# A change to a kernel

A Trainium2 kernel in Tile. Each change is traced through the code before it is run; then its result is given, and at the end why.

## The reference

~~~python
import numpy as np
import jax
import jax.numpy as jnp
def _softmax(x, axis=-1):
    return jax.nn.softmax(x, axis=axis)
def _gelu(x):
    return jax.nn.gelu(x, approximate=True)
def _silu(x):
    return jax.nn.silu(x)
def _sigmoid(x):
    return jax.nn.sigmoid(x)
def _layernorm(x, axis=-1, eps=1e-05):
    m = jnp.mean(x, axis=axis, keepdims=True)
    v = jnp.var(x, axis=axis, keepdims=True)
    return (x - m) / jnp.sqrt(v + eps)
def _scatter_add(tgt, idx, src, axis=0):
    return tgt.at[idx].add(src)
def _segment_sum(src, seg, n):
    return jax.ops.segment_sum(src, seg, n)
kernel_name = 'mk_seq_preln_d1_jaxref_r8_61decb'
def setup_inputs(seed: int=0):
    np.random.seed(seed)
    _w = jnp.asarray
    def _L0_attn_setup():
        import jax, jax.numpy as jnp
        import numpy as np
        import math
        NH, NKV, D = (32, 8, 128)
        def _alibi_slopes(n):
            cp2 = 2 ** math.floor(math.log2(n))
            base = 2.0 ** (-8.0 / cp2)
            slopes = base ** np.arange(1, cp2 + 1, dtype=np.float32)
            if cp2 != n:
                extra_base = 2.0 ** (-4.0 / cp2)
                extra = extra_base ** np.arange(1, 1 + 2 * (n - cp2), 2, dtype=np.float32)
                slopes = np.concatenate([slopes, extra])
            return slopes.astype(np.float32)
        key = jax.random.key(seed)
        k1, k2, k3 = jax.random.split(key, 3)
        B, S, H = (4, 128, 512)
        qkv_out = NH * D + 2 * NKV * D
        return {'hidden_states': jax.random.normal(k1, (B, S, H), jnp.float32) * 0.02, 'w_qkv': jax.random.normal(k2, (H, qkv_out), jnp.float32) * 0.02, 'w_o': jax.random.normal(k3, (NH * D, H), jnp.float32) * 0.02}
    _L0_attn_in = _L0_attn_setup()
    def _L0_ffn_setup():
        import jax, jax.numpy as jnp
        import numpy as np
        IN_F = 512
        OUT_F = 512
        N_CLUSTERS = 64
        THRESHOLD = 0.01
        TEMPERATURE = 0.1
        BATCH, SEQ = (4, 256)
        key = jax.random.key(seed)
        k1, k2, k3, k4, k5 = jax.random.split(key, 5)
        s = 1.0 / np.sqrt(IN_F)
        return {'input': jax.random.normal(k1, (BATCH, SEQ, IN_F), dtype=jnp.float32), 'weight': jax.random.normal(k2, (OUT_F, IN_F), dtype=jnp.float32) * s, 'bias': jax.random.uniform(k3, (OUT_F,), dtype=jnp.float32, minval=-s, maxval=s), 'centroids': jax.random.normal(k4, (N_CLUSTERS, IN_F), dtype=jnp.float32) * s, 'assignments': jax.random.randint(k5, (OUT_F,), 0, N_CLUSTERS, dtype=jnp.int32)}
    _L0_ffn_in = _L0_ffn_setup()
    _d = {'L0_attn_hidden_states': _L0_attn_in['hidden_states'], 'L0_attn_w_qkv': _L0_attn_in['w_qkv'], 'L0_attn_w_o': _L0_attn_in['w_o'], 'L0_ffn_weight': _L0_ffn_in['weight'], 'L0_ffn_bias': _L0_ffn_in['bias'], 'L0_ffn_centroids': _L0_ffn_in['centroids'], 'L0_ffn_assignments': _L0_ffn_in['assignments']}
    _x0 = _d['L0_attn_hidden_states']
    _d['L0_attn_hidden_states'] = jax.random.normal(jax.random.fold_in(jax.random.key(seed), 1), (8, 256, 512), dtype=_x0.dtype)
    del _x0
    return _d
def reference(L0_attn_hidden_states, L0_attn_w_qkv, L0_attn_w_o, L0_ffn_weight, L0_ffn_bias, L0_ffn_centroids, L0_ffn_assignments):
    def _L0_attn_ref(hidden_states, w_qkv, w_o):
        import jax, jax.numpy as jnp
        import numpy as np
        import math
        NH, NKV, D = (32, 8, 128)
        def _alibi_slopes(n):
            cp2 = 2 ** math.floor(math.log2(n))
            base = 2.0 ** (-8.0 / cp2)
            slopes = base ** np.arange(1, cp2 + 1, dtype=np.float32)
            if cp2 != n:
                extra_base = 2.0 ** (-4.0 / cp2)
                extra = extra_base ** np.arange(1, 1 + 2 * (n - cp2), 2, dtype=np.float32)
                slopes = np.concatenate([slopes, extra])
            return slopes.astype(np.float32)
        B, S, H = hidden_states.shape
        G = NH // NKV
        scale = D ** (-0.5)
        qkv = hidden_states @ w_qkv
        q = qkv[..., :NH * D].reshape(B, S, NKV, G, D)
        k = qkv[..., NH * D:NH * D + NKV * D].reshape(B, S, NKV, D)
        v = qkv[..., NH * D + NKV * D:].reshape(B, S, NKV, D)
        scores = jnp.einsum('bqhgd,bkhd->bhgqk', q, k) * scale
        slopes = jnp.asarray(_alibi_slopes(NH)).reshape(NKV, G)
        pos = jnp.arange(S)
        rel = pos[:, None] - pos[None, :]
        sqrt_dist = jnp.sqrt(jnp.maximum(rel, 0).astype(jnp.float32))
        bias = -slopes[:, :, None, None] * sqrt_dist
        bias = jnp.where(rel[None, None] >= 0, bias, -jnp.inf)
        attn = jax.nn.softmax(scores + bias[None], axis=-1)
        out = jnp.einsum('bhgqk,bkhd->bqhgd', attn, v).reshape(B, S, NH * D)
        return out @ w_o
    def _L0_ffn_ref(input, weight, bias, centroids, assignments):
        import jax, jax.numpy as jnp
        import numpy as np
        IN_F = 512
        OUT_F = 512
        N_CLUSTERS = 64
        THRESHOLD = 0.01
        TEMPERATURE = 0.1
        BATCH, SEQ = (4, 256)
        shape = input.shape
        x = input.reshape(-1, shape[-1])
        dots = jax.nn.softmax(x @ centroids.T / TEMPERATURE, axis=-1)
        hits = dots > THRESHOLD
        query_sel = jnp.any(hits, axis=1)
        cluster_sel = jnp.any(hits, axis=0)
        row_sel = cluster_sel[assignments]
        dense = x @ weight.T + bias
        out = jnp.where(query_sel[:, None] & row_sel[None, :], dense, jnp.zeros((), dense.dtype))
        return out.reshape(*shape[:-1], -1)
    x = L0_attn_hidden_states
    x = x + _L0_attn_ref(_layernorm(x, axis=-1), L0_attn_w_qkv, L0_attn_w_o)
    x = x + _L0_ffn_ref(_layernorm(x, axis=-1), L0_ffn_weight, L0_ffn_bias, L0_ffn_centroids, L0_ffn_assignments)
    return x
_drawn_inputs = setup_inputs
def setup_inputs(seed=0):
    import zlib
    import numpy as np
    out = dict(_drawn_inputs(seed))
    spreads = {}
    factors = {'L0_ffn_bias': 3.354}
    for name, (base, spread) in spreads.items():
        noise = np.random.default_rng([zlib.crc32(name.encode()), seed]).standard_normal(out[name].shape)
        drawn = base * np.exp(spread * noise) if base else spread * noise
        out[name] = jnp.asarray(drawn.astype(out[name].dtype))
    for name, factor in factors.items():
        out[name] = (out[name] * factor).astype(out[name].dtype)
    return out
~~~

## The kernel

This version passes the check below. Parts that the changes do not touch are left out, as marked.

~~~python
import math
from contextlib import ExitStack
import numpy as np
import concourse.bass as bass
import concourse.bacc as bacc
import concourse.tile as tile
from concourse import mybir
from concourse.bass import ts
from concourse.bass_utils import run_bass_kernel_spmd
from concourse.masks import make_identity
from concourse._compat import with_exitstack
F32 = mybir.dt.float32
I32 = mybir.dt.int32
AF = mybir.ActivationFunctionType
ALU = mybir.AluOpType
AX = mybir.AxisListType
PSUM = bass.MemoryType.PSUM
B, S, H = 8, 256, 512
NH, NKV, D = 32, 8, 128
G = NH // NKV
NCL = 64
P = 128
NC_H = H // P
PT_TOK = 2 * S
NPAIR = B // 2
TPP = PT_TOK // P
NT = B * S // P
EPS = 1e-5
THRESHOLD = 0.01
TEMPERATURE = 0.1
MASKED = 3.0e38
X2_BUFS = 8
Q = P // 2
DQ = 5 * Q
def alibi_slopes(n):
    base = 2.0 ** (-8.0 / n)
    return [float(s) for s in base ** np.arange(1, n + 1, dtype=np.float32)]
def sqrt_distances():
    r = np.arange(P // 2)
    quarter = lambda *n: np.concatenate([r + i * (P // 2) for i in n])
    def block(k, q):
        k, q = k[:, None], q[None, :]
        return np.where(q >= k, np.sqrt(np.maximum(q - k, 0).astype(np.float32)), np.float32(MASKED))
    own = block(r, r)
    d = np.concatenate([block(quarter(0, 1), quarter(1, 3, 2)), np.concatenate([own, own]),
                        block(quarter(3, 2), quarter(3))], axis=1)
    return np.ascontiguousarray(d.astype(np.float32))
# ... lines 48 to 60 left out
):
    nc = tc.nc
    xf = x.flatten_outer_dims()
    of = out.flatten_outer_dims()
    slopes = alibi_slopes(NH)
    ctx.enter_context(tc.manual_schedule())
    const = ctx.enter_context(tc.tile_pool(name="const", bufs=1))
    wpool = ctx.enter_context(tc.tile_pool(name="w", bufs=1))
    work = ctx.enter_context(tc.tile_pool(name="work", bufs=1))
    small = ctx.enter_context(tc.tile_pool(name="small", bufs=4))
    dram = ctx.enter_context(tc.tile_pool(name="dram", bufs=4, space=bass.MemoryType.DRAM))
    p_acc = ctx.enter_context(tc.tile_pool(name="p_acc", bufs=3, space=PSUM))
    p_long = ctx.enter_context(tc.tile_pool(name="p_long", bufs=1, space=PSUM))
    p_sc = ctx.enter_context(tc.tile_pool(name="p_sc", bufs=2, space=PSUM))
    p_tp = ctx.enter_context(tc.tile_pool(name="p_tp", bufs=1, space=PSUM))
    x2_hbm = [dram.tile([PT_TOK, H], F32, tag=f"x2_hbm{p}", name=f"x2_hbm{p}", bufs=1) for p in range(NPAIR - 2)]
    y_hbm = [dram.tile([PT_TOK, H], F32, tag=f"y_hbm{p}", name=f"y_hbm{p}", bufs=1) for p in range(NPAIR - 2)]
    alibi_hbm = [dram.tile([P, G * DQ], F32, tag=f"al_hbm{kv}", name=f"al_hbm{kv}", bufs=1) for kv in range(NKV)]
    sub = ALU.subtract
    gp, ve = nc.gpsimd.tensor_tensor, nc.vector.tensor_tensor
    def a_side(raw, s1, s2, s4):
        return dict(A11=raw[0], A12=raw[1], A21=raw[2], A22=raw[3], S1=s1, S2=s2, S3=raw[2], S4=s4)
    def b_side(raw, t1, t2, t4):
        return dict(B11=raw[0], B12=raw[1], B21=raw[2], B22=raw[3], T1=t1, T2=t2, T3=raw[1], T4=t4)
    def a_sums(tt, a, which="S1 S2 S3 S4"):
        for s in which.split():
            if callable(a[s]):
                a[s] = a[s]()
            if s == "S1":
                tt(a["S1"], a["A21"], a["A22"], ALU.add)
            elif s == "S2":
                tt(a["S2"], a["S1"], a["A11"], sub)
            elif s == "S3":
                tt(a["S3"], a["A11"], a["A21"], sub)
            else:
                tt(a["S4"], a["A12"], a["S2"], sub)
    def b_sums(tt, b, which="T1 T2 T3 T4"):
        for s in which.split():
            if callable(b[s]):
                b[s] = b[s]()
            if s == "T1":
                tt(b["T1"], b["B12"], b["B11"], sub)
            elif s == "T2":
                tt(b["T2"], b["B22"], b["T1"], sub)
            elif s == "T3":
                tt(b["T3"], b["B22"], b["B12"], sub)
            else:
                tt(b["T4"], b["B21"], b["T2"], sub)
    FACTORS = {1: ("A11", "B11"), 2: ("A12", "B21"), 3: ("S4", "B22"), 4: ("A22", "T4"),
               5: ("S1", "T1"), 6: ("S2", "T2"), 7: ("S3", "T3")}
    def strassen(name, tag, a, b, pairs, c, n):
        ps = {}
        def product(i, bank, first):
            mms = pairs(a[FACTORS[i][0]], b[FACTORS[i][1]])
            for j, (cols, lhsT, rhs) in enumerate(mms):
                nc.tensor.matmul(bank[:, cols], lhsT=lhsT, rhs=rhs, start=first and j == 0,
                                 stop=j == len(mms) - 1, skip_group_check=True)
        def like(bank, x):
            return bank[:, :n] if len(x.shape) == 2 else bank[:, :n].rearrange("p (e t) -> p e t", e=x.shape[1])
        def step(i):
            if i in (1, "5p") or i == 5 and 5 not in ps:
                at = 1 if i == 1 else 5
                pool, t = (p_long, tag) if i == 1 else (p_acc, "acc")
                ps[at] = pool.tile([P, 512], F32, tag=t, name=f"ps_{name}{'ac'[at == 5]}")
# ... lines 125 to 130 left out
            elif i == 2:
                bank = p_acc.tile([P, 512], F32, tag="acc", name=f"ps_{name}b")
# ... lines 133 to 140 left out
    x2 = {}
    def load_x2(t):
        x2[t] = work.tile([P, H], F32, tag="x2", name=f"x2_{t}", bufs=X2_BUFS)
        nc.sync.dma_start(x2[t], xf[ts(t, P), :])
    xn_sb = {}
    wv, wk, wq, wo = {}, {}, {}, {}
    HH = H // 2
    def load_wv(p, half, behind=None):
        w = wpool.tile([P, NC_H, 512], F32, tag="wv", name="wv")
        if behind is not None:
            nc.gpsimd.tensor_copy(w[:, 0, :1], behind[:, 0, :1])
        nc.sync.dma_start(
            w, w_qkv[:, (NH + NKV) * D + half * 512 : (NH + NKV) * D + (half + 1) * 512]
            .rearrange("(c p) n -> p c n", p=P))
        wv[p, half] = [w[:, 2 * k : 2 * k + 2, ts(m, HH)] for m in range(2) for k in range(2)]
    def load_w_ffn():
        w = wpool.tile([P, NC_H, H + NCL], F32, tag="wv", name="w_ffn")
        nc.sync.dma_start(w[:, :, :H], w_ffn_t.rearrange("(c p) n -> p c n", p=P))
        nc.sync.dma_start(w[:, :, H:], centroids_t.rearrange("(c p) n -> p c n", p=P))
        return w
    def load_wk(p, j, between=None):
        w = wpool.tile([P, NC_H, 2 * D], F32, tag="wk", name="wk")
        src = w_qkv[:, (NH + 2 * j) * D : (NH + 2 * j + 2) * D].rearrange("(c p) n -> p c n", p=P)
        if between is None:
            nc.sync.dma_start(w, src)
        else:
            nc.sync.dma_start(w[:, :, :D], src[:, :, :D])
            between()
            nc.sync.dma_start(w[:, :, D:], src[:, :, D:])
        wk[p, j] = [w[:, 2 * k : 2 * k + 2, ts(m, D)] for m in range(2) for k in range(2)]
    def sum_weights(tt, blocks, at, n, which="S1 S2 S3 S4"):
        s = wpool.tile([P, 3, 2, n], F32, tag="e_t", name="e_t")
        blocks[at] = a_side(blocks[at], *(s[:, j] for j in range(3)))
        a_sums(tt, blocks[at], which)
    def load_wq(g):
        kv = g % NKV
        w = wpool.tile([P, NC_H, G * D], F32, tag="wq", name="wq", bufs=2)
        nc.sync.dma_start(
            w, w_qkv[:, kv * G * D : (kv + 1) * G * D].rearrange("(c p) n -> p c n", p=P))
        v = w.rearrange("p (k c) (e m d) -> p k c e m d", k=2, e=2, m=2)
        s = [lambda n=n, b=b: wpool.tile([P, 2, 2, D], F32, tag=f"wq_{n}", name=f"wq_{n}", bufs=b)
             for n, b in (("s1", 2), ("s2", 1), ("s4", 1))]
        wq[g] = a_side([v[:, k, :, :, m, :] for m in range(2) for k in range(2)], *s)
    def load_wo(g):
        kv = g % NKV
        w = wpool.tile([P, 2, 2, 2, HH], F32, tag="wo", name="wo", bufs=2)
        nc.sync.dma_start(
            w.rearrange("p e k n c -> p (e k) (n c)"),
            w_o[kv * G * D : (kv + 1) * G * D, :].rearrange("(h p) n -> p h n", p=P))
        t = [lambda n=n, b=b: wpool.tile([P, 2, HH], F32, tag=f"wo_{n}", name=f"wo_{n}", bufs=b)
             for n, b in (("t1", 2), ("t2", 1), ("t4", 1))]
        wo[g] = b_side([w[:, :, k, n, :] for k in range(2) for n in range(2)], *t)
# ... lines 193 to 195 left out
    eps = const.tile([P, 1], F32, name="eps")
    nc.gpsimd.memset(eps, EPS)
    ones = const.tile([P, P], F32, name="ones")
    nc.gpsimd.memset(ones, 1.0)
    ident = const.tile([P, P], F32, name="ident")
    make_identity(nc, ident)
    dist_sb = const.tile([P, DQ], F32, name="dist_sb")
    nc.gpsimd.dma_start(dist_sb, dist)
    prob_max = const.tile([P, NCL], F32, name="prob_max")
    nc.vector.memset(prob_max, 0.0)
    bias_bc = const.tile([P, H], F32, name="bias_bc")
    def norm_stats(*tiles):
        n = len(tiles)
        mv = small.tile([P, 2, 2], F32, tag="mv", name="mv", bufs=2)[:, :n]
        for j, t in enumerate(tiles):
            stats = small.tile([P, 6], F32, tag="stats", name=f"stats_{t}")
            nc.vector.bn_stats(stats, x2[t])
            nc.vector.bn_aggr(mv[:, j], stats)
        return mv, tiles
    def norm_root(found):
        mv, tiles = found
        rstd = small.tile([P, 2], F32, tag="rstd", name="rstd", bufs=2)[:, : len(tiles)]
        nc.scalar.activation(rstd, mv[:, :, 1], AF.Sqrt, bias=eps)
        return mv, tiles, rstd
    def norm_scale(found):
        mv, tiles, rstd = found
        nc.vector.reciprocal(rstd, rstd)
        shift = small.tile([P, 2], F32, tag="shift", name="shift", bufs=2)[:, : len(tiles)]
        nc.vector.scalar_tensor_tensor(shift, mv[:, :, 0], -1.0, rstd, ALU.mult, ALU.mult)
        return tiles, rstd, shift
    def norm_write(found, tags=("xn", "xn"), by_vector=False):
        tiles, rstd, shift = found
        for j, t in enumerate(tiles):
            xn = xn_sb[t] = work.tile([P, H], F32, tag=tags[j], name=f"xn_{t}", bufs=2)
            if by_vector:
                nc.vector.tensor_scalar(xn, x2[t], rstd[:, j : j + 1], shift[:, j : j + 1], ALU.mult, ALU.add)
                continue
            nc.scalar.activation(xn, x2[t], AF.Identity, bias=shift[:, j : j + 1], scale=rstd[:, j : j + 1])
    def normalise(found, tags=("xn", "xn")):
        norm_write(norm_scale(norm_root(found)), tags)
    def transpose_into(dst, xn, t, tp=None, copy=nc.scalar.copy):
        if tp is None:
            tp = p_tp.tile([P, 512], F32, tag="tp", name=f"tpx_{t}")
        for c in range(NC_H):
            nc.tensor.transpose(tp[:, ts(c, P)], xn[:, ts(c, P)], ident)
        copy(dst, tp.rearrange("p (c q) -> p c q", c=NC_H))
    xT = {}
    xB = {}
    def norm_tile(p, i, **kw):
        if i == 0:
            xT[p] = work.tile([P, NC_H, PT_TOK], F32, tag="xT", name="xT", bufs=2)
        t = p * TPP + i
        transpose_into(xT[p][:, :, ts(i, P)], xn_sb[t], t, **kw)
    def sum_x(p, which):
        if p in xB:
            b_sums(ve, xB[p], which)
            return
        s = work.tile([P, 3, 2, S], F32, tag="xT_t", name="xT_t")
        xB[p] = b_side([xT[p][:, 2 * k : 2 * k + 2, ts(n, S)] for k in range(2) for n in range(2)],
                       *(s[:, j] for j in range(3)))
        b_sums(ve, xB[p], which)
    kT_sb, qT_sb, v_sb = {}, {}, {}
    def project_v(p, half, i):
        if i == 0:
            v_sb[p, half] = work.tile([P, TPP, 512], F32, tag="v", name="v", bufs=2)
        v = v_sb[p, half]
        return strassen("v", "aw", wv[p, half], xB[p],
                        lambda w, x: [(slice(0, HH), x[:, c, ts(i, P)], w[:, c, :]) for c in range(2)],
                        [v[:, n * 2 + i, ts(m, HH)] for m in range(2) for n in range(2)], HH)
    def project_k(p, j):
        kT = kT_sb[p, j] = work.tile([P, 2, PT_TOK], F32, tag="kT", name="kT", bufs=2)
        return strassen("k", "aw", wk[p, j], xB[p],
                        lambda w, x: [(slice(0, S), w[:, c, :], x[:, c, :]) for c in range(2)],
                        [kT[:, m, ts(n, S)] for m in range(2) for n in range(2)], S)
    def project_q(g):
        qT = qT_sb[g] = work.tile([P, G, PT_TOK], F32, tag="qT", name="qT", bufs=2)
        v = qT.rearrange("p (e m) t -> p e m t", m=2)
        return strassen("q", "aq", wq[g], xB[g // NKV],
                        lambda w, x: [(ts(e, S), w[:, c, e, :], x[:, c, :]) for e in range(2) for c in range(2)],
                        [v[:, :, m, ts(n, S)] for m in range(2) for n in range(2)], 512)
    bias_sb = {}
    def alibi_bias(g):
        p, kv = divmod(g, NKV)
        t = bias_sb[g] = work.tile([P, G * DQ], F32, tag="alibi", name="alibi", bufs=2)
# ... lines 280 to 292 left out
    AT_E, AT_D = G * 3 * Q, G * 4 * Q
    J0, JS = AT_D // 32, G * DQ // 32
    QT = Q // 32
    s_sb, inv_sb, bc_sb = {}, {}, {}
    quarters = lambda t0, at, n: slice(t0 + at * Q, t0 + (at + n) * Q)
    def scores(u, i):
        g, bb = divmod(u, 2)
# ... lines 300 to 302 left out
        if i == 0:
            s_sb[u] = work.tile([P, G * DQ], F32, tag="s", name="s", bufs=3)
        s = s_sb[u]
        if i < 2:
            n = 6 * Q
            sc = p_sc.tile([P, 512], F32, tag="sc", name="sc")[:, :n]
            nc.tensor.matmul(sc, lhsT=kT[:, quarters(t0, 0, 2)], rhs=qT[:, 2 * i : 2 * i + 2, quarters(t0, 1, 3)],
                             start=True, stop=True)
            nc.vector.scalar_tensor_tensor(s[:, ts(i, n)], sc, D ** -0.5, bias[:, ts(i, n)], ALU.mult, ALU.add)
        else:
            sc = p_tp.tile([P, 512], F32, tag="tp", name="sc_late")
            for k, (half, key, query) in enumerate(((0, 0, 0), (1, 3, 3), (0, 2, 2), (1, 3, 2))):
                nc.tensor.matmul(sc[ts(half, Q), ts(k // 2, G * Q)], lhsT=kT[:, quarters(t0, key, 1)],
                                 rhs=qT[:, :, quarters(t0, query, 1)], start=k < 2, stop=True, skip_group_check=True)
            nc.vector.scalar_tensor_tensor(s[:, AT_E:], sc, D ** -0.5, bias[:, AT_E:], ALU.mult, ALU.add)
    def over_keys(s, r, which, op):
        a = r[:, which * J0 : which * J0 + JS]
        nc.vector.tensor_reduce(a, s.rearrange("p (j q) -> p j q", q=32), AX.X, op, apply_transpose=True)
        first = a[:, : AT_E // 32].rearrange("p (h j) -> p h j", h=G)
        own = a[:, AT_E // 32 : J0]
        rest = a[:, J0:]
        heads = lambda x: x.rearrange("p (h j) -> p h j", h=G)
        nc.vector.tensor_tensor(first[:, :, QT : 2 * QT], first[:, :, QT : 2 * QT], heads(rest), op)
        nc.vector.tensor_tensor(first[Q:, :, 2 * QT :], first[Q:, :, 2 * QT :], heads(own[Q:]), op)
        nc.vector.memset(own[Q:], -MASKED if op == ALU.max else 0.0)
    def over_quadrants(u, r, has_max, has_sum):
        lo, hi = (0 if has_max else J0), (2 * J0 if has_sum else J0)
        tp = p_tp.tile([P, 512], F32, tag="tp", name="tp_r")
        nc.tensor.transpose(tp[:hi, :P], r[:, :hi], ident)
        row = small.tile([2 * J0, 32], F32, tag="row", name="row", bufs=2)
        for on, a, b, op in ((has_max, 0, J0, ALU.max), (has_sum, J0, 2 * J0, ALU.add)):
            if on:
                nc.vector.tensor_reduce(row[a:b], tp[a:b, :P].rearrange("j (c q) -> j q c", q=32), AX.X, op)
        if has_sum:
            nc.vector.reciprocal(row[J0:], row[J0:])
        hbm = dram.tile([2 * J0, 32], F32, tag="row_hbm", name="row_hbm")
        nc.sync.dma_start(hbm[lo:hi], row[lo:hi])
        flat = lambda x: x.rearrange("j q -> (j q)")
        for on, i in ((has_max, 0), (has_sum, 1)):
            if on:
                if i == 0 or u == 0:
                    bc_sb[u] = work.tile([P, 2, AT_D], F32, tag="bc", name="bc")
                to = bc_sb[min(u, NU - 1)][:, i if u < NU else 0]
                if i == 1:
                    inv_sb[u - 1] = to
                    nc.sync.dma_start(to, flat(hbm[J0:]).partition_broadcast(P))
                else:
                    nc.sync.dma_start(to, flat(hbm[:J0]).partition_broadcast(P))
    def subtract_max(u, i):
        s, mx = s_sb[u], bc_sb[u][:, 0]
        heads = lambda x: x.rearrange("p (h q) -> p h q", h=G)
        mx_of = lambda quarter: heads(mx[:, :AT_E])[:, :, ts((1, 3, 2).index(quarter), Q)]
        if i == 0:
            gp(s[:, :AT_E], s[:, :AT_E], mx[:, :AT_E], sub)
            gp(s[:Q, AT_E:AT_D], s[:Q, AT_E:AT_D], mx[:Q, AT_E:], sub)
        else:
            for at, own, quarter in ((AT_E, slice(Q, P), 2), (AT_D, slice(0, P), 3)):
                x = heads(s[own, at : at + G * Q])
                gp(x, x, mx_of(quarter)[own], sub)
    o_sb = {}
    av_sb = {}
    def attend(u, i):
        g, bb = divmod(u, 2)
        p, kv = divmod(g, NKV)
        v = v_sb[p, kv // 4]
        vc = ts(kv % 4, D)
        i0 = bb * 2
        heads = lambda x: x.rearrange("p (h q) -> p h q", h=G)
        pT, inv = s_sb[u], inv_sb[u]
        first, inv_first = heads(pT[:, :AT_E]), heads(inv[:, :AT_E])
        mm = lambda out, lhsT, rhs, start, stop: nc.tensor.matmul(out, lhsT=lhsT, rhs=rhs, start=start, stop=stop,
                                                                  skip_group_check=True)
        if i == 0:
            a, b = av_sb[u] = [p_acc.tile([P, 512], F32, tag="acc", name="av") for _ in range(2)]
            mm(a[:, : G * Q], v[:Q, i0, vc], pT[:Q, AT_E:AT_D], True, False)
            mm(heads(b)[:, :, Q:], v[Q:, i0 + 1, vc], heads(pT[Q:, AT_E:AT_D]), True, False)
            return
        a, b = av_sb[u]
        if i == 1:
            oT = work.tile([P, 2, 2, 2, P], F32, tag="oT", name="oT")
            o_s = work.tile([P, 3, 2, P], F32, tag="o_s", name="o_s")
# ... lines 384 to 386 left out
        if i == 1:
            mm(heads(b), v[:, i0, vc], first[:, :, Q:], False, False)
            mm(heads(b)[:, :, :Q], v[:, i0 + 1, vc], heads(pT[:, AT_D:]), False, True)
            ve(out[:, :, 1, :], heads(b), inv_first[:, :, Q:], ALU.mult)
            a_sums(gp, o_sb[u][1], "S1")
        else:
            mm(a[:, G * Q :], v[:, i0, vc], first[:, :, :Q], False, True)
            ve(out[:, :, 0, :Q], heads(a[:, : G * Q]), heads(inv[:, AT_E:]), ALU.mult)
            ve(out[:, :, 0, Q:], heads(a[:, G * Q :]), inv_first[:, :, :Q], ALU.mult)
            a_sums(gp, o_sb[u][1], "S2 S3 S4")
    late_adds = []
    def project_out(u):
        direct = u == NU - 1
        g, bb = divmod(u, 2)
        a, b = o_sb[u][1], wo[g]
        t = g // NKV * TPP + bb * 2
        c11, c12, c21, c22 = (x2[t + m][:, ts(n, HH)] for m in range(2) for n in range(2))
        snap = None if direct else work.tile([P, 3, HH], F32, tag="snap", name="snap")
        ps = {}
        def product(i, bank, first):
            x, y = a[FACTORS[i][0]], b[FACTORS[i][1]]
            for e in range(2):
                nc.tensor.matmul(bank[:, :HH], lhsT=x[:, e, :], rhs=y[:, e, :], start=first and e == 0,
                                 stop=e == 1, skip_group_check=True)
        def step(i):
            if i in (1, 6, 7, 4):
                if i == 1:
                    ps[1] = p_long.tile([P, 512], F32, tag="aw", name="ps_oa")
                product(i, ps[1], i == 1)
                if i == 4:
                    nc.vector.tensor_add(c21, c21, ps[1][:, :HH])
                else:
                    j, c = {1: (0, c11), 6: (1, c12), 7: (2, c22)}[i]
                    if direct:
                        nc.vector.tensor_add(c, c, ps[1][:, :HH])
                        return
                    nc.scalar.copy(snap[:, j], ps[1][:, :HH])
                    late_adds.append((c, snap[:, j]))
            elif i == 2:
                bank = p_acc.tile([P, 512], F32, tag="acc", name="ps_ob")
                product(2, bank, True)
                nc.vector.tensor_add(c11, c11, bank[:, :HH])
            else:
                if i == 5:
                    ps[5] = p_acc.tile([P, 512], F32, tag="acc", name="ps_oc")
                product(i, ps[5], i == 5)
                c = c22 if i == 5 else c12
                nc.vector.tensor_add(c, c, ps[5][:, :HH])
        return step
    def flush_adds():
        for c, s in late_adds:
            gp(c, c, s, ALU.add)
        late_adds.clear()
    y_sb, xnT_sb, stores = {}, {}, []
    def ffn_transpose(t, tag="xnT", **kw):
        xnT_sb[t] = work.tile([P, NC_H, P], F32, tag=tag, name=f"xnT_{tag}")
        transpose_into(xnT_sb[t], xn_sb[t], t, **kw)
    ffn_sb = {}
    SPLIT = (1, 2, 3)
    def ffn_product(t, w, at, n, bank, chunks=range(NC_H)):
        for c in chunks:
            nc.tensor.matmul(bank[:, :n], lhsT=xnT_sb[t][:, c, :], rhs=w[:, c, at : at + n],
                             start=c == 0, stop=c == NC_H - 1)
    def ffn_logits_product(t, w_ffn, pool=p_sc, tag="sc"):
        lg = pool.tile([P, 512], F32, tag=tag, name="lg")
        ffn_product(t, w_ffn, H, NCL, lg)
        ffn_sb[t] = lg[:, :NCL]
    def ffn_dense(t, w_ffn, chunks=range(NC_H), pool=p_acc, tag="acc"):
        if 0 in chunks:
            y_sb[t] = [pool.tile([P, 512], F32, tag=tag, name="ps_f")]
        ffn_product(t, w_ffn, 0, H, y_sb[t][0], chunks)
    def ffn_second(t, w_ffn):
        second = p_sc.tile([P, 512], F32, tag="sc", name="ps_lg")
        ffn_product(t, w_ffn, HH, HH + NCL, second)
        ffn_sb[t] = second[:, HH : HH + NCL]
        y_sb[t] = [None, second[:, :HH]]
    def ffn_first(t, w_ffn):
        first = p_acc.tile([P, 512], F32, tag="acc", name="ps_f")
        ffn_product(t, w_ffn, 0, HH, first)
        y_sb[t][0] = first[:, :HH]
    def ffn_max(t):
        lg = ffn_sb[t]
        nmax = small.tile([P, 1], F32, tag="cmax", name="cmax")
        nc.vector.tensor_reduce(nmax, lg, AX.X, ALU.max, negate=True)
        nc.vector.tensor_scalar(nmax, nmax, 1.0 / TEMPERATURE, None, ALU.mult)
        ffn_sb[t] = lg, nmax
    def ffn_exp(t, e=None):
        lg, nmax = ffn_sb[t]
        if e is None:
            e = small.tile([P, NCL], F32, tag="e", name="e", bufs=3)
        esum = small.tile([P, 1], F32, tag="esum", name="esum")
        nc.scalar.activation(e, lg, AF.Exp, bias=nmax, scale=1.0 / TEMPERATURE, accum_out=esum)
        ffn_sb[t] = e, esum
    def ffn_bias_add(t, y=None):
        if y is None:
            y = work.tile([P, H], F32, tag="y", name="y", bufs=2)
        n = H // len(y_sb[t])
        for h, ps in enumerate(y_sb[t]):
            nc.vector.tensor_add(y[:, ts(h, n)], ps, bias_bc[:, ts(h, n)])
        y_sb[t] = y
    def ffn_hits(t):
        e, esum = ffn_sb[t]
        nc.vector.reciprocal(esum, esum)
        nc.vector.scalar_tensor_tensor(prob_max, e, esum, prob_max, ALU.mult, ALU.max)
    def ffn_qsel(t):
        e, rec = ffn_sb[t]
        qsel = small.tile([P, 1], F32, tag="qsel", name="qsel")
        nc.vector.tensor_reduce(qsel, e, AX.X, ALU.max)
        nc.vector.tensor_scalar(qsel, qsel, rec, THRESHOLD, ALU.mult, ALU.is_gt)
        ffn_sb[t] = qsel
    def ffn_end(t):
        p, i = divmod(t, TPP)
        y, qsel = y_sb[t], ffn_sb[t]
        if t in SPLIT:
            nc.vector.tensor_scalar(y, y, qsel, None, ALU.mult)
        else:
            nc.vector.scalar_tensor_tensor(y, y, qsel, x2[t], ALU.mult, ALU.add)
        if p < NPAIR - 2:
            stores.append((y_hbm[p][ts(i, P), :], y))
            stores.append((x2_hbm[p][ts(i, P), :], x2[t]))
    NG = NPAIR * NKV
    NU = 2 * NG
    SPP = 2 * NKV
    onehot = const.tile([NCL, H], F32, name="onehot")
    def load_assignments():
        asg = work.tile([NCL, H], I32, tag="y", name="asg", bufs=2)
        nc.sync.dma_start(asg, assignments.partition_broadcast(NCL))
        return asg
    def onehot_of_columns(asg):
        wrap = work.tile([NCL, H], F32, tag="y", name="wrap", bufs=2)
        nc.vector.tensor_copy(onehot, asg)
        nc.vector.tensor_scalar(wrap, onehot, 0.0, float(NCL), ALU.is_lt, ALU.mult)
        nc.vector.tensor_add(onehot, onehot, wrap)
        nc.vector.tensor_scalar(onehot, onehot, 0.0, float(NCL - 1), ALU.max, ALU.min)
        cid_i = const.tile([NCL, 1], I32, name="cid_i")
        nc.gpsimd.iota(cid_i, pattern=[[0, 1]], base=0, channel_multiplier=1)
        cid = const.tile([NCL, 1], F32, name="cid")
        nc.vector.tensor_copy(cid, cid_i)
        nc.vector.tensor_scalar(onehot, onehot, cid, None, ALU.is_equal)
    warm = small.tile([P, 1], F32, tag="qsel", name="warm")
    nc.scalar.activation(warm, eps, AF.Sqrt)
    tp1 = p_sc.tile([P, 512], F32, tag="sc", name="tpx_1")
    tp2 = p_sc.tile([P, 512], F32, tag="sc", name="tpx_2")
    for i in range(6):
        nc.tensor.matmul(tp1[:, :P], lhsT=ones, rhs=ones, start=True, stop=True)
    for i in range(6):
        h = slice(i % 2 * 64, i % 2 * 64 + 64)
        nc.tensor.matmul((tp1, tp2)[i % 2][:, :P], lhsT=ones[h, :], rhs=ones[h, :], start=True, stop=True)
    for i in range(6):
        h = slice(i % 2 * 64, i % 2 * 64 + 64)
        nc.tensor.matmul(tp1[h, :P], lhsT=ones[:, :64], rhs=ones, start=True, stop=True)
    found0 = norm_root(norm_stats(0))
    found1 = norm_root(norm_stats(1))
    norm_write(norm_scale(found0))
    norm_write(norm_scale(found1), by_vector=True)
    found23 = norm_stats(2, 3)
    norm_tile(0, 0)
    sum_x(0, "")
    norm_tile(0, 1, tp=tp1)
    norm_write(norm_scale(norm_root(found23)), tags=("y", "y"))
    sum_weights(gp, wk, (0, 0), D, "S1")
    load_wv(0, 0, wk[0, 0]["S1"])
    a_sums(gp, wk[0, 0], "S2 S3 S4")
    a_sums(gp, wq[0], "S1 S2")
    load_wq(1)
    load_wo(0)
    nc.sync.dma_start(bias_bc, ffn_bias.partition_broadcast(P))
    k, q = project_k(0, 0), project_q(0)
    k(1), k(2)
    norm_tile(0, 2, tp=tp2, copy=nc.vector.tensor_copy)
    norm_tile(0, 3)
    sum_x(0, "T1 T2")
    a_sums(gp, wq[0], "S3 S4")
    alibi_bias(0)
    q(1), q(2)
    sum_x(0, "T3 T4")
    k("5p"), q(6), k(6), q(7), k(7), k(5), q(4), k(4)
    q_first = q
    a_sums(gp, wq[1], "S1 S2 S3")
    w_ffn = None
    y_late = None
    back = []
    last = NT - TPP
    first_late = last - TPP
    found = None
    for u in range(NU + 2):
# ... lines 573 to 575 left out
        own, old, out_ = u < NU, 0 < u <= NU, u >= 2
        more_q, more_p = own and g + 1 < NG, own and p + 1 < NPAIR
        r = small.tile([P, J0 + JS], F32, tag="r", name="r", bufs=2) if own or old else None
        nothing = lambda i: None
# ... lines 580 to 587 left out
        flush_adds()
        if bb == 0 and g >= 1:
            b_sums(gp, wo[g - 1], "T2 T4")
        if 1 < u < NU:
            subtract_max(u - 1, 0), subtract_max(u - 1, 1)
        e, qq = nothing, nothing
        if own and u > 0 and slot in (0, 1, 8, 9):
            e = project_v(p, slot // 8, bb)
        elif own and slot in (3, 7, 11):
            e = project_k(p, (slot + 1) // 4)
        elif more_p and slot == 15:
            e = project_k(p + 1, 0)
        if more_q:
# ... lines 601 to 604 left out
        def w(*steps):
            for i in steps:
                if out_:
                    if i == 1:
                        ww[0] = project_out(u - 2)
                    ww[0](i)
# ... lines 611 to 640 left out
        def norm(part):
            nonlocal found
            if t_norm is not None:
                found = (lambda _: norm_stats(t_norm, t_norm + 1), norm_root, norm_scale, norm_write)[part](found)
                if part == 3:
                    nc.scalar.activation(small.tile([P, 1], F32, tag="qsel", name="warm"), eps, AF.Exp)
        def max_and_old():
            over_keys(s_sb[u], r, 0, ALU.max)
            if u > 0 and slot in (0, 8):
                a_sums(ve, wv[p, slot // 8], "S3 S4")
        def more_sums():
            if more_p and slot == 14:
                sum_x(p + 1, "T3 T4")
        def exp_old():
            if u > 1:
                first = s_sb[u - 1][:, :AT_E]
                nc.scalar.activation(first, first, AF.Exp)
        def exp_rest():
            if u > 1:
                rest = s_sb[u - 1][:, AT_E:]
                nc.scalar.activation(rest, rest, AF.Exp)
        def sum_old():
            if old:
                over_keys(s_sb[u - 1], r, 1, ALU.add)
        alone = u == 0 or NU - 2 <= u < NU
        def rows_max():
            if alone:
                over_quadrants(u, r, True, False)
        def rows():
            if old:
                over_quadrants(u, r, own and not alone, True)
        def behind_rows():
            f(3)
            norm(2)
            if own and (slot == 7 or slot == 15 and more_p):
                sum_weights(ve, wv, (p, 1) if slot == 7 else (p + 1, 0), HH, "S1 S2")
            if more_p and slot == 13:
                sum_x(p + 1, "T1 T2")
        def av(i):
            if out_:
                attend(u - 2, 1 + i)
        def x(i):
            if more_p and slot in (11, 12):
                norm_tile(p + 1, 2 * (slot - 11) + i, copy=(nc.vector.tensor_copy, nc.scalar.copy)[i])
        if u == 0:
            k(3), max_and_old()
            sum_weights(ve, wv, (0, 0), HH, "")
            e = project_v(0, 0, 0)
            q_first("5p"), e(1), q_first(5), e(2), rows_max(), q_first(3)
            a_sums(ve, wv[0, 0])
            qq(1), qq(2), e(6), e(7), e(5), qq(6), e(4), e(3), qq(7)
        elif u == 1:
            e(1), qq(4), e(2), max_and_old(), sum_old(), e(6), qq(5), e(7), e(5), e(4), e(3), qq(3), rows()
        elif bb == 0 and own:
            qq(1), e(1), max_and_old(), e(2), f(0), av(0), e(6), exp_old(), av(1), exp_rest(), more_sums(), f(1), rows_max(), f(1.5), e(7), qq(2)
            if u == 4:
                onehot_of_columns(asg)
            f(2), norm(0), e(5), e(4), qq(6), e(3), x(0), w(1), x(1), sum_old(), w(2, 5, 6), norm(1)
            if slot == 12 and more_p:
                rows(), qq(7)
            else:
# ... lines 702 to 719 left out
        elif bb == 0:
            sum_old(), av(0), f(0), av(1), f(1), rows()
            ffn_first(t_ffn, w_ffn), w(1, 5)
            ffn_max(t_ffn), ffn_exp(t_ffn)
            f(2), w(6)
            flush_adds()
            ffn_hits(t_old), ffn_qsel(t_old), ffn_end(t_old)
            w(2, 7)
            flush_adds()
# ... lines 729 to 731 left out
        else:
            av(0), f(0), ffn_hits(t_old), ffn_qsel(t_old)
            found = norm_scale(norm_root(found))
            av(1), norm_write(found, tags=("y", "y")), f(1), ffn_end(t_old)
# ... lines 736 to 740 left out
            ffn_transpose(last + 1, "snap", tp=p_long.tile([P, 512], F32, tag="aq", name="tpx_late"))
            norm_write(norm_scale(found))
            ffn_hits(t_ffn), w(4), ffn_qsel(t_ffn)
            normalise(norm_stats(last + 3))
            ffn_first(t_ffn, w_ffn)
        for dst, src in stores:
            nc.sync.dma_start(dst, src)
        stores.clear()
        if bb == 0:
            if own and g + 2 < NG:
                load_wq(g + 2)
            if more_q:
                alibi_bias(g + 1)
                a_sums(gp, wq[g + 1], "S4")
            if slot in (2, 6, 10) and own or more_p and slot == 14:
                sum_weights(gp, wk, (p + (slot == 14), (slot + 2) // 4 % 4), D)
        else:
            if own and g + 2 < NG:
                a_sums(gp, wq[g + 2], "S1 S2 S3")
            if own:
                b_sums(gp, wo[g], "T1 T3")
            if more_q:
                load_wo(g + 1)
        if own and slot in (0, 4, 8):
            load_wk(p, slot // 4 + 1)
        if more_p and slot == 12:
            load_wk(p + 1, 0)
        if own and slot == 1 and 0 < p < NPAIR - 1 or u == NU - 6:
            w_ffn = load_w_ffn()
        if own and slot == (6 if 0 < p < NPAIR - 1 else 4):
            load_wv(p, 1)
        if more_p and slot == 10:
            load_wv(p + 1, 0)
        if more_p and slot == 8:
            for i in range(TPP):
                load_x2((p + 1) * TPP + i)
        if u == 2:
            asg = load_assignments()
        if u == NU - 3:
            y_late = work.tile([P, TPP, H], F32, tag="v", name="y_late", bufs=2)
        if u == NU:
            for i, (tag, pool) in enumerate((("xT", work), ("wq", wpool))):
                both = []
                for hbm in (x2_hbm[i], y_hbm[i]):
                    t = pool.tile([P, TPP, H], F32, tag=tag, name=f"back_{tag}", bufs=2)
                    nc.sync.dma_start(t, hbm.rearrange("(i p) h -> p i h", p=P))
                    both.append(t)
                back.append(both)
            y_last = [work.tile([P, 2, H], F32, tag=tag, name=f"y_{tag}", bufs=2) for tag in ("kT", "alibi")]
    y_of = lambda i: y_last[i // 2][:, i % 2, :]
    copy = nc.vector.tensor_copy
    ffn_logits_product(last, w_ffn)
    ffn_transpose(last + 2, copy=copy)
    ffn_bias_add(last - 1, y_late[:, TPP - 1, :])
    ffn_logits_product(last + 1, w_ffn, p_long, "aq")
    ffn_transpose(last + 3, "o_s", tp=p_acc.tile([P, 512], F32, tag="acc", name="tpx_late"), copy=copy)
    ffn_max(last), ffn_exp(last)
    ffn_max(last + 1), ffn_exp(last + 1)
    ffn_logits_product(last + 2, w_ffn, p_long, "aw"), ffn_logits_product(last + 3, w_ffn)
    ffn_max(last + 2), ffn_exp(last + 2)
    ffn_max(last + 3), ffn_exp(last + 3, work.tile([P, NCL], F32, tag="kT", name="e_last", bufs=2))
    ffn_dense(last, w_ffn, (0, 1, 2))
    for i in range(TPP):
        ffn_hits(last + i)
    hits = work.tile([P, NCL], F32, tag="s", name="hits", bufs=3)
    nc.vector.tensor_scalar(hits, prob_max, THRESHOLD, None, ALU.is_gt)
    cnt = p_tp.tile([P, 512], F32, tag="tp", name="cnt")
    nc.tensor.matmul(cnt[:NCL, :P], lhsT=hits, rhs=ones, start=True, stop=True)
    ffn_qsel(last)
    csel = work.tile([NCL, P], F32, tag="oT", name="csel")
    nc.vector.tensor_scalar(csel, cnt[:NCL, :P], 0.0, None, ALU.is_gt)
    rsel = p_tp.tile([P, 512], F32, tag="tp", name="rsel")
    nc.tensor.matmul(rsel, lhsT=csel, rhs=onehot, start=True, stop=True)
    ffn_end(last - 1)
    for i in (1, 2, 3):
        ffn_qsel(last + i)
    for i in range(TPP):
        nc.vector.scalar_tensor_tensor(y_of(i), bias_bc, ffn_sb[last + i], x2[last + i], ALU.mult, ALU.add)
    ffn_dense(last, w_ffn, (3,)), ffn_dense(last + 1, w_ffn), ffn_dense(last + 2, w_ffn)
    for h, (pool, tag) in enumerate(((p_acc, "acc"), (p_sc, "sc"))):
        half = pool.tile([P, 512], F32, tag=tag, name="ps_f")
        ffn_product(last + 3, w_ffn, h * HH, HH, half)
        y_sb[last + 3] = y_sb.get(last + 3, []) + [half[:, :HH]]
    rsel_sb = work.tile([P, H], F32, tag="s", name="rsel_sb", bufs=3)
    def store(t, xt, queue, cols=slice(0, H)):
        if t % 2:
            for i in range(2):
                queue.dma_start(of[t * P + (1 - i) * Q : t * P + (2 - i) * Q, cols], xt[ts(i, Q), cols])
        else:
            queue.dma_start(of[ts(t, P), cols], xt[:, cols])
    def choose(t, mask, xt, yt, queue, cols=slice(0, H), done=False):
        if t >= last and not done:
            for ps in y_sb[t] if len(y_sb[t]) == 1 else [y_sb[t][cols.start // HH]]:
                nc.vector.scalar_tensor_tensor(yt[:, cols], ps, ffn_sb[t], yt[:, cols], ALU.mult, ALU.add)
        nc.vector.copy_predicated(xt[:, cols], mask[:, cols].bitcast(I32), yt[:, cols])
        store(t, xt, queue, cols)
    def choose_split(t, queue):
        xt, yt = back[0][0][:, t, :], back[0][1][:, t, :]
        gp(yt, yt, rsel_sb, ALU.mult)
        gp(xt, xt, yt, ALU.add)
        store(t, xt, queue)
    sp, act = nc.sync, nc.scalar
    choose(8, rsel, x2[8], y_sb[8], sp)
    nc.scalar.copy(rsel_sb, rsel)
    nc.vector.scalar_tensor_tensor(y_of(0), y_sb[last][0], ffn_sb[last], y_of(0), ALU.mult, ALU.add)
    choose(9, rsel, x2[9], y_sb[9], act)
    choose(10, rsel, x2[10], y_sb[10], sp)
    choose_split(SPLIT[0], act)
    choose(11, rsel, x2[11], y_sb[11], sp)
    choose(last, rsel, x2[last], y_of(0), sp, done=True)
    choose(0, rsel, back[0][0][:, 0, :], back[0][1][:, 0, :], sp)
    choose_split(SPLIT[1], act)
    choose(last + 1, rsel, x2[last + 1], y_of(1), sp)
    xt, yt = back[1]
    nc.vector.copy_predicated(xt, rsel.bitcast(I32).unsqueeze(1).to_broadcast([P, TPP, H]), yt)
    to = of[PT_TOK : 2 * PT_TOK, :].rearrange("(b m n p) h -> p b m n h", b=2, m=2, n=2)
    xt = xt.rearrange("p (b m) h -> p b m h", m=2)
    for i in range(2):
        for m in range(2):
            (sp, act)[i].dma_start(to[:, :, m, 1 - i if m else i], xt[ts(i, Q), :, m])
    choose_split(SPLIT[2], act)
    choose(last + 2, rsel, x2[last + 2], y_of(2), sp)
    choose(last + 3, rsel, x2[last + 3], y_of(3), act, slice(0, HH))
    choose(last + 3, rsel, x2[last + 3], y_of(3), sp, slice(HH, H))
def kernel(**inputs):
    arrays = {
        "x": np.ascontiguousarray(
            inputs["L0_attn_hidden_states"].reshape(B, 4, Q, H)[:, [0, 1, 3, 2]].reshape(B, S, H)),
        "w_qkv": np.ascontiguousarray(inputs["L0_attn_w_qkv"]),
        "w_o": np.ascontiguousarray(inputs["L0_attn_w_o"]),
        "w_ffn_t": np.ascontiguousarray(np.asarray(inputs["L0_ffn_weight"]).T),
        "ffn_bias": np.ascontiguousarray(inputs["L0_ffn_bias"]),
        "centroids_t": np.ascontiguousarray(np.asarray(inputs["L0_ffn_centroids"]).T),
        "assignments": np.ascontiguousarray(inputs["L0_ffn_assignments"]),
        "dist": sqrt_distances(),
    }
    nc = bacc.Bacc("TRN2", target_bir_lowering=False, num_devices=1)
    args = [
        nc.dram_tensor(f"in_{name}", a.shape, mybir.dt.from_np(a.dtype), kind="ExternalInput").ap()
        for name, a in arrays.items()
    ]
    args.append(nc.dram_tensor("out_0", (B, S, H), F32, kind="ExternalOutput").ap())
    with tile.TileContext(nc) as tc:
        block_kernel(tc, *args)
    r = run_bass_kernel_spmd(nc, [{f"in_{name}": a for name, a in arrays.items()}], core_ids=[0])
    return r.results[0]["out_0"]
~~~

## The check

Each version is built for the chip and then run in the instruction-level simulator with its race detector on. The run must end, and the outputs must be finite and agree with the reference within bounds. A version can fail by a data race, a semaphore race, a deadlock, NaN or inf, wrong values, a read of memory that it has not written, or a refusal by the build. The simulator fills memory that was never written with NaN and refuses most reads of bytes that still belong to an earlier tile. Tile gives a tile its slot at its first write; tiles of one tag take their slots in the order in which the code first writes them, while other ready work may be reordered; a deadlock over slots is found when the kernel is built.

## Change 1, to the kernel above

~~~diff
--- before.py
+++ after.py
@@ -442,19 +442,26 @@
         xnT_sb[t] = work.tile([P, NC_H, P], F32, tag=tag, name=f"xnT_{tag}")
         transpose_into(xnT_sb[t], xn_sb[t], t, **kw)
     ffn_sb = {}
-    SPLIT = (1, 2, 3)
-    def ffn_product(t, w, at, n, bank, chunks=range(NC_H)):
+    SPLIT = (0, 1, 2, 3)
+    def ffn_product(t, w, at, n, bank, chunks=range(NC_H), onto=False):
         for c in chunks:
             nc.tensor.matmul(bank[:, :n], lhsT=xnT_sb[t][:, c, :], rhs=w[:, c, at : at + n],
-                             start=c == 0, stop=c == NC_H - 1)
+                             start=c == 0 and not onto, stop=c == NC_H - 1, skip_group_check=onto)
+    def bank_of_bias(t, pool=p_acc, tag="acc", parts=1):
+        n = H // parts
+        y_sb[t] = []
+        for i in range(parts):
+            bank = pool.tile([P, 512], F32, tag=tag, name="ps_f")
+            nc.scalar.copy(bank[:, :n], bias_bc[:, ts(i, n)])
+            y_sb[t].append(bank[:, :n])
     def ffn_logits_product(t, w_ffn, pool=p_sc, tag="sc"):
         lg = pool.tile([P, 512], F32, tag=tag, name="lg")
         ffn_product(t, w_ffn, H, NCL, lg)
         ffn_sb[t] = lg[:, :NCL]
-    def ffn_dense(t, w_ffn, chunks=range(NC_H), pool=p_acc, tag="acc"):
-        if 0 in chunks:
-            y_sb[t] = [pool.tile([P, 512], F32, tag=tag, name="ps_f")]
-        ffn_product(t, w_ffn, 0, H, y_sb[t][0], chunks)
+    def ffn_dense(t, w_ffn, chunks=range(NC_H)):
+        n = H // len(y_sb[t])
+        for i, bank in enumerate(y_sb[t]):
+            ffn_product(t, w_ffn, i * n, n, bank, chunks, onto=True)
     def ffn_second(t, w_ffn):
         second = p_sc.tile([P, 512], F32, tag="sc", name="ps_lg")
         ffn_product(t, w_ffn, HH, HH + NCL, second)
@@ -794,6 +801,7 @@
     ffn_bias_add(last - 1, y_late[:, TPP - 1, :])
     ffn_logits_product(last + 1, w_ffn, p_long, "aq")
     ffn_transpose(last + 3, "o_s", tp=p_acc.tile([P, 512], F32, tag="acc", name="tpx_late"), copy=copy)
+    bank_of_bias(last)
     ffn_max(last), ffn_exp(last)
     ffn_max(last + 1), ffn_exp(last + 1)
     ffn_logits_product(last + 2, w_ffn, p_long, "aw"), ffn_logits_product(last + 3, w_ffn)
@@ -804,6 +812,7 @@
         ffn_hits(last + i)
     hits = work.tile([P, NCL], F32, tag="s", name="hits", bufs=3)
     nc.vector.tensor_scalar(hits, prob_max, THRESHOLD, None, ALU.is_gt)
+    bank_of_bias(last + 1), bank_of_bias(last + 2), bank_of_bias(last + 3, p_sc, "sc", parts=2)
     cnt = p_tp.tile([P, 512], F32, tag="tp", name="cnt")
     nc.tensor.matmul(cnt[:NCL, :P], lhsT=hits, rhs=ones, start=True, stop=True)
     ffn_qsel(last)
@@ -812,56 +821,53 @@
     rsel = p_tp.tile([P, 512], F32, tag="tp", name="rsel")
     nc.tensor.matmul(rsel, lhsT=csel, rhs=onehot, start=True, stop=True)
     ffn_end(last - 1)
-    for i in (1, 2, 3):
-        ffn_qsel(last + i)
-    for i in range(TPP):
-        nc.vector.scalar_tensor_tensor(y_of(i), bias_bc, ffn_sb[last + i], x2[last + i], ALU.mult, ALU.add)
-    ffn_dense(last, w_ffn, (3,)), ffn_dense(last + 1, w_ffn), ffn_dense(last + 2, w_ffn)
-    for h, (pool, tag) in enumerate(((p_acc, "acc"), (p_sc, "sc"))):
-        half = pool.tile([P, 512], F32, tag=tag, name="ps_f")
-        ffn_product(last + 3, w_ffn, h * HH, HH, half)
-        y_sb[last + 3] = y_sb.get(last + 3, []) + [half[:, :HH]]
+    ffn_qsel(last + 1), ffn_qsel(last + 2)
     rsel_sb = work.tile([P, H], F32, tag="s", name="rsel_sb", bufs=3)
-    def store(t, xt, queue, cols=slice(0, H)):
+    nc.scalar.copy(rsel_sb, rsel)
+    ffn_dense(last, w_ffn, (3,))
+    for i in range(1, TPP):
+        ffn_dense(last + i, w_ffn)
+    sp, act = nc.sync, nc.scalar
+    def store(t, xt, queues, cols=slice(0, H)):
         if t % 2:
             for i in range(2):
-                queue.dma_start(of[t * P + (1 - i) * Q : t * P + (2 - i) * Q, cols], xt[ts(i, Q), cols])
+                queues[i].dma_start(of[t * P + (1 - i) * Q : t * P + (2 - i) * Q, cols], xt[ts(i, Q), cols])
         else:
-            queue.dma_start(of[ts(t, P), cols], xt[:, cols])
-    def choose(t, mask, xt, yt, queue, cols=slice(0, H), done=False):
-        if t >= last and not done:
-            for ps in y_sb[t] if len(y_sb[t]) == 1 else [y_sb[t][cols.start // HH]]:
-                nc.vector.scalar_tensor_tensor(yt[:, cols], ps, ffn_sb[t], yt[:, cols], ALU.mult, ALU.add)
-        nc.vector.copy_predicated(xt[:, cols], mask[:, cols].bitcast(I32), yt[:, cols])
-        store(t, xt, queue, cols)
+            queues[0].dma_start(of[ts(t, P), cols], xt[:, cols])
+    def choose(t, yt, queues, h=0):
+        cols = slice(0, H)
+        if t >= last:
+            ps = y_sb[t][h]
+            cols = ts(h, H // len(y_sb[t]))
+            nc.vector.scalar_tensor_tensor(yt[:, cols], ps, ffn_sb[t], x2[t][:, cols], ALU.mult, ALU.add)
+        nc.vector.copy_predicated(x2[t][:, cols], rsel[:, cols].bitcast(I32), yt[:, cols])
+        store(t, x2[t], queues, cols)
     def choose_split(t, queue):
         xt, yt = back[0][0][:, t, :], back[0][1][:, t, :]
         gp(yt, yt, rsel_sb, ALU.mult)
         gp(xt, xt, yt, ALU.add)
-        store(t, xt, queue)
-    sp, act = nc.sync, nc.scalar
-    choose(8, rsel, x2[8], y_sb[8], sp)
-    nc.scalar.copy(rsel_sb, rsel)
-    nc.vector.scalar_tensor_tensor(y_of(0), y_sb[last][0], ffn_sb[last], y_of(0), ALU.mult, ALU.add)
-    choose(9, rsel, x2[9], y_sb[9], act)
-    choose(10, rsel, x2[10], y_sb[10], sp)
+        store(t, xt, (queue, queue))
+    def choose_back(b):
+        xt, yt = (x[:, 2 * b : 2 * b + 2, :] for x in back[1])
+        nc.vector.copy_predicated(xt, rsel.bitcast(I32).unsqueeze(1).to_broadcast([P, 2, H]), yt)
+        for m in range(2):
+            store(TPP + 2 * b + m, xt[:, m, :], ((sp, sp), (act, act))[m])
+    choose(8, y_sb[8], (sp, sp))
+    choose(9, y_sb[9], (act, act))
+    choose(10, y_sb[10], (sp, sp))
+    choose_back(0)
     choose_split(SPLIT[0], act)
-    choose(11, rsel, x2[11], y_sb[11], sp)
-    choose(last, rsel, x2[last], y_of(0), sp, done=True)
-    choose(0, rsel, back[0][0][:, 0, :], back[0][1][:, 0, :], sp)
-    choose_split(SPLIT[1], act)
-    choose(last + 1, rsel, x2[last + 1], y_of(1), sp)
-    xt, yt = back[1]
-    nc.vector.copy_predicated(xt, rsel.bitcast(I32).unsqueeze(1).to_broadcast([P, TPP, H]), yt)
-    to = of[PT_TOK : 2 * PT_TOK, :].rearrange("(b m n p) h -> p b m n h", b=2, m=2, n=2)
-    xt = xt.rearrange("p (b m) h -> p b m h", m=2)
-    for i in range(2):
-        for m in range(2):
-            (sp, act)[i].dma_start(to[:, :, m, 1 - i if m else i], xt[ts(i, Q), :, m])
-    choose_split(SPLIT[2], act)
-    choose(last + 2, rsel, x2[last + 2], y_of(2), sp)
-    choose(last + 3, rsel, x2[last + 3], y_of(3), act, slice(0, HH))
-    choose(last + 3, rsel, x2[last + 3], y_of(3), sp, slice(HH, H))
+    choose(11, y_sb[11], (sp, act))
+    choose(last, y_of(0), (sp, sp))
+    choose_back(1)
+    choose_split(SPLIT[1], sp)
+    ffn_qsel(last + 3)
+    choose(last + 1, y_of(1), (sp, act))
+    choose_split(SPLIT[2], sp)
+    choose(last + 2, y_of(2), (act, act))
+    choose(last + 3, y_of(3), (sp, sp), 0)
+    choose_split(SPLIT[3], act)
+    choose(last + 3, y_of(3), (sp, act), 1)
 def kernel(**inputs):
     arrays = {
         "x": np.ascontiguousarray(
~~~

### Trace

1. The hunks, in order.
- Hunk 1: `SPLIT` gains tile 0. `ffn_product` gains `onto`, which forces `start=False` on every chunk. The new `bank_of_bias` takes PSUM tiles ("acc" or "sc") and fills them from `bias_bc` with `nc.scalar.copy`. `ffn_dense` no longer allocates and always uses `onto=True`.
- Hunk 2: `bank_of_bias(last)` takes one "acc" tile after "tpx_late".
- Hunk 3: two more "acc" tiles for tiles 13 and 14, and two "sc" tiles with 256 columns each for tile 15, placed after `hits`.
- Hunk 4: the bias pre-add into `y_of(i)` is removed. The `rsel_sb` copy moves up. `store` takes two queues. `choose` computes `ps*qsel + x2`. `choose_back` splits pair 1 in two. `ffn_qsel(last + 3)` moves later, and tile 0 goes through `choose_split`.
Constants: NT = 16, TPP = 4, last = 12, HH = 256.

2. Legality of the new operands. `nc.scalar.copy` writes fp32 into PSUM from SBUF, a 4-byte dtype. In `choose`, the `scalar_tensor_tensor` has one PSUM tensor input (`ps`), a pointer scalar and `x2[t]` in SBUF. `copy_predicated` has only `rsel` in PSUM. `choose_split` gives GpSimd `rsel_sb` and the `back` tiles, all in SBUF. Each operand is allowed where it stands.

3. Does the "acc" tag (bufs=3) deadlock? The tail allocates "tpx_late", then banks for tiles 12, 13 and 14. The readers of "tpx_late" and of tile 11's `ps_f` (`ffn_bias_add(last - 1, ...)`) are issued before the three new banks. The three banks live together until `choose`, which fills exactly 3 slots. No "acc" tile follows them. The ScalarE copy for tile 12 waits only on earlier work, so no cycle forms here.

4. Does the "sc" tag (bufs=2) deadlock? The tail order is `lg`(12), `lg`(15), then halves 0 and 1 of tile 15. The `lg` tiles are last read by `ffn_max` and `ffn_exp`; `ffn_qsel` reads `e` in SBUF. `ffn_exp(last + 3)` stands ahead of both copies on ScalarE, so both slots are free when the copies are reached.

5. Is the seed kept? The Trainium skill, page "PSUM — Partial Sum Buffer", states that ScalarE writes neither set nor clear the written-bits. It states that a matmul without the first flag adds where the bit is set and overwrites where it is clear. It also states that a first-flag matmul clears the bits of the whole 2 KiB bank on the quadrants it writes. It warns that only a zero seed is safe either way. With `onto=True`, chunk 0 adds to the bias only in columns whose bit the bank's earlier matmuls left set. Each bank's history is traced next.

6. Tile 15 in "sc". The two slots last held `lg`(12) and `lg`(15), unless one slot was reused twice, which step 7 covers. `ffn_product(t, w_ffn, H, NCL, lg)` writes `bank[:, :64]` with `start=c == 0` on 128 partitions. That clears the bits of all four quadrants of the bank and then sets columns 0 to 63 only.
- `bank_of_bias` writes the bias into columns 0 to 255, and the bits are unchanged.
- `ffn_dense(15)` with i = 0, n = 256, c = 0 has `start` False. Columns 0 to 63 add to `bias[0:64]`, and columns 64 to 255 are overwritten by the product.
- c = 1, 2, 3 then add normally.
The bias is lost in 192 of 256 columns of any half that lands on an `lg` bank.

7. Does this hang on slot choice? `lg`(15) is the last "sc" tile before the halves. The two halves are live together, so they occupy both slots. One of them therefore certainly follows `lg`(15) with no matmul in between. The other follows `lg`(12) or, if that slot was reused, an earlier "sc" tile. The loss in at least one half, columns 64 to 255 or 320 to 511 of the output, is certain on every schedule.

8. The "acc" banks for tiles 12 to 14. These three take all three slots. Their printed predecessors include `ps_f` of `ffn_first`, which writes `bank[:, :256]` with start and leaves columns 256 to 511 clear. They also include `ps_ob` and `ps_oc`, which write `[:, :HH]` likewise, and "tpx_late", written by four fp32 transposes. Lines 729 to 740 are partly left out, so the exact pairing cannot be formed. A 512-column dense product on a bank last started by a 256-column group loses the bias in columns 256 to 511. This adds to the fault in step 7 but is not needed for it.

9. Is the lost term large enough to see? s = 1/sqrt(512) = 0.0442, and the factor 3.354 gives a bias uniform within ±0.148. The output is `ps*qsel + x2` where `rsel` is set. The largest of 64 softmax values is at least 1/64 = 0.0156, which is above 0.01, so `qsel` is 1 for every token. With 2048 tokens nearly every cluster is hit, so `rsel` is set for nearly all columns. Errors up to 0.148 reach 128 rows × at least 192 columns, on outputs of order 1. All values stay finite, because every column is written by both the copy and the matmul before `choose` reads it.

10. Is a group with no start refused? `skip_group_check=onto` is True on exactly those matmuls, which is the flag named for the group check. `ffn_first`, `ffn_second` and the logits keep `start=c == 0` with the check on. The printed lines show no refusal.

11. Tile 0 in `SPLIT`. `ffn_end(0)` now stores `y*qsel` to `y_hbm[0]`. `choose_split(0)` forms `x2 + y*qsel*rsel_sb`, where `rsel` is `csel` times `onehot`, 0 or 1. The result agrees with the reference. `rsel_sb` is written by the moved copy before the first `gp` read.

12. `choose_back` rows. For b = 0, m = 0, t = 4 stores rows 512 to 639 straight. For m = 1, t = 5 is odd: i = 0 sends partitions 0 to 63 to rows 704 to 767, and i = 1 sends partitions 64 to 127 to rows 640 to 703. This undoes the host order `[0, 1, 3, 2]`. For b = 1, t = 6 and 7 cover rows 768 to 1023. All sixteen tiles are stored once, tile 15 in two column halves.

13. Moved reads. `ffn_qsel(15)` precedes `choose(15, ...)`, and `e_last` has tag "kT". `y_of(0)` is also tagged "kT" with bufs=2, and it is now first written in `choose(12)`, so two tiles share two slots. "qsel" has bufs=4. Tiles 12, 13, 14 and 15 take four slots, and tile 11's `qsel` is released by `ffn_end(last - 1)` before tile 15's is written. The removed pre-add took only its own waits with it, since `choose` now writes `yt[:, cols]` before `copy_predicated` reads it. `rsel` is read by ScalarE and VectorE from one tile, an access Tile orders by bank.

14. Weighing. No refusal, deadlock, race or unwritten read follows from steps 2 to 4 and 10 to 13. The fault of steps 6 and 7 is certain. The simulator follows the written-bits, so the bias of tile 15 is overwritten where the logits group left them clear, and probably parts of tiles 12 to 14 as well. The forecast is a run that ends with finite outputs off by up to about 0.148 in those columns.

Verdict before the run: it gives wrong values (chance of passing: 4 in 100).

### Result

The version gave wrong values.

~~~text
output 0 (8, 256, 512): relative error 2.311e-02 (under 2e-2 is asked for); farthest at (6, 199, 466): 2.497584819793701 for 2.645737409591675
~~~

## Trying a fix

Steps 5 to 8 found it. Flat token 6*256 + 199 = 1735 lies in tile 13, and column 466 in step 8's uncleared-seed range, 256 to 511. The 0.1482 gap is one bias. `bank_of_bias` must set written-bits: one starting identity matmul seeds every bank, whatever its history.

~~~diff
--- before.py
+++ after.py
@@ -453,5 +453,6 @@
         for i in range(parts):
             bank = pool.tile([P, 512], F32, tag=tag, name="ps_f")
-            nc.scalar.copy(bank[:, :n], bias_bc[:, ts(i, n)])
+            nc.tensor.matmul(bank[:, :n], lhsT=ident, rhs=bias_bc[:, ts(i, n)],
+                             start=True, stop=True, skip_group_check=True)
             y_sb[t].append(bank[:, :n])
     def ffn_logits_product(t, w_ffn, pool=p_sc, tag="sc"):
~~~

The identity product writes the bias and sets the bits of exactly its n columns, so every later chunk adds, in both "acc" and "sc" banks. Tile and slot counts stay the same. TensorE now waits for the slots itself, but their readers depend only on earlier work, so no cycle is expected. A second value fault hidden behind the bias error is the remaining risk, and a small one. Chance of passing: 93 in 100.

The patched version passed the check.

The run confirms that seeding through TensorE restores the values; which earlier group left the bits of tile 13's bank clear is not shown, as step 8 formed no pairing and the order rests partly on left-out lines. The patched version was not run on a chip. "uncleared-seed range" reads wrongly: in columns 256 to 511 the bits were clear. The patch cures the fault. It gives up ScalarE's seeding for five more matmuls on TensorE. Adding the bias in SBUF would also do.

## Why change 1 failed

By the Trainium skill, "PSUM — Partial Sum Buffer", ScalarE writes leave the written-bits alone, and an unflagged matmul overwrites where they are clear. Before the change, `start=c == 0` made each dense product independent of its bank's history, and the bias was added in SBUF. By that page a chip would lose the bias too, with no error raised (not run).

The trace in hindsight. The forecast was right. Step 5 gave the rule and steps 6 and 7 decided it from tile 15's "sc" banks.

The reported point lies in tile 13, the "acc" case that step 8 left open on left-out lines and called "not needed"; the result shows a loss there. The loss in tile 15 is not shown by the message, and the patched version seeds both kinds of bank through TensorE. Step 10 inferred what `skip_group_check` does from its name; the version ran to its end with no refusal. Step 9 assumed the error large enough without knowing the bound; 2.311e-02 against 2e-2 was a narrow margin.

To carry over. When a change seeds a PSUM bank with a non-zero value from ScalarE or VectorE and drops `start` from the first matmul, find which columns TensorE has written since the bank's written-bits were last cleared: the seed is overwritten wherever the bits are clear.
